# A change to a kernel

A Trainium2 kernel in raw Bass. Each change is traced through the code before it is run; then its result is given, and at the end why.

## The kernel

This version passes the check below. Parts that the changes do not touch are left out, as marked.

~~~python
from contextlib import ExitStack
import concourse.bass as bass
from concourse import mybir
F32 = mybir.dt.float32
BF16 = mybir.dt.bfloat16
ALU = mybir.AluOpType
ACT = mybir.ActivationFunctionType
X = mybir.AxisListType.X
P = 128
BANK = 512
EPS = 1e-5
NORM2_MIN = 1e-24
# ... lines 13 to 15 left out
def hybrid_kernel(nc, x, ln_g, ln_b, in_w, conv_w, conv_b, xproj_w, dt_w, dt_b, A_log, D, out_w,
                  Wqkv, temp, Wout, bout, router_w, w1, w2, out):
    NB, T, C = x.shape
    DI = D.shape[0]
    NS = A_log.shape[0]
    TAPS = conv_w.shape[2]
    PAD = TAPS - 1
    NE, _, FF = w1.shape
    NH = temp.shape[0]
    HD = C // NH
    DH = DI // P
    FC = FF // P
    TB = T // P
    TH = T // BANK
    QB = BANK // P
    NBC = 2 * NS
# ... lines 32 to 35 left out
    with ctx:
        def sb(name, shape, dt=F32):
# ... lines 38 to 40 left out
        def sem(name):
            return ctx.enter_context(nc.semaphore(name))
        ident = sb("ident", [P, P])
# ... lines 44 to 46 left out
        cols = sb("cols", [P, 4 * DH + 2])
        convb, dtw, dtb, Dcol = (cols[:, i * DH:(i + 1) * DH] for i in range(4))
        gcol, bcol = cols[:, 4 * DH:4 * DH + 1], cols[:, 4 * DH + 1:4 * DH + 2]
        convw = sb("convw", [P, DH, TAPS])
        Aneg = sb("Aneg", [P, NS])
        tapw = sb("tapw", [P, TAPS, DI])
        zw = sb("zw", [P, DI])
        xpw = sb("xpw", [P, DH, 1 + NBC])
# ... lines 55 to 61 left out
        xnT = sb("xnT", [P, PAD + T])
        ypost = [sb(f"ypost{i}", [P, DH, T]) for i in range(2)]
        zs = [sb(f"zs{i}", [P, DH, T]) for i in range(2)]
        delta = [sb(f"delta{i}", [P, DH, T]) for i in range(2)]
        du = [sb(f"du{i}", [P, DH, T]) for i in range(2)]
        bcs = sb("bcs", [3 * NBC, 2, T], BF16)
        soft = sb("soft", [P, DH, T])
        xn = soft[:, 0, :].rearrange("p (b c) -> p b c", c=C)
# ... lines 70 to 110 left out
        in_raw = dA[0][:, 0, 0:512].rearrange("p (j c) -> p j c", j=4)
        tap_raw = dA[0][:, 1, :].rearrange("p (k j c) -> p k j c", k=TAPS, j=DH)
        xp_raw = dA[1][0:1 + NBC, 0, 0:DI]
        out_raw = dA[1][:, 1, 0:DI]
        qkv_raw = dA[2][:, 0, 0:C]
        wout_raw = dA[2][:, 0, C:2 * C]
        rout_raw = dA[2][0:NE, 1, 0:C]
        cols_raw = dA[2][0:4 * DH + 2, 1, P:2 * P]
# ... lines 119 to 128 stand in the diff
        ffn_bank = [ps(f"ffn_bank{i}", [P, BANK]) for i in range(3)]
# ... lines 130 to 135 stand in the diff
        taps_scaled = sem("taps_scaled")
        turned = sem("turned")
        turn_kept = sem("turn_kept")
        setup_act = sem("setup_act")
        setup_dve = sem("setup_dve")
        x_loaded = sem("x_loaded")
        xh_loaded = sem("xh_loaded")
        m_dve = sem("m_dve")
        m_act = sem("m_act")
        m_stats = sem("m_stats")
        m_rsqrt = sem("m_rsqrt")
        xn_ready = sem("xn_ready")
        prep_full = sem("prep_full")
        prep_free = sem("prep_free")
        bc_hi = sem("bc_hi")
# ... lines 151 to 157 stand in the diff
        delta_added = sem("delta_added")
        du_ready = sem("du_ready")
        yinit = sem("yinit")
        dA_ready = sem("dA_ready")
        scanned = sem("scanned")
        bc_full = sem("bc_full")
# ... lines 164 to 170 left out
        h_dve = sem("h_dve")
        a_dve = sem("a_dve")
# ... lines 173 to 184 left out
        xr_added = [sem(f"xr_added{i}") for i in range(TH)]
        stored = sem("stored")
        N_LOADS = 16
        BC_USES = 2 * TH * NS
        P_CONV = TH
        P_BC = P_CONV + DH * TH
# ... lines 191 to 196 stand in the diff
        S_QKV, S_LGT, S_PIX, S_AOUT = (6, 8), 9, (10, 11), (12, 13)
        H_SIDE, A_SIDE = 5, 12
        assert GROUPS == 4 and TH * FC * GE == 16
        SLOTS = ["B0", "B1", "B2", "B3", "A0", "A1", "A2", "A3"]
        assert NS == 2 * len(SLOTS)
        def has(i, lag):
# ... lines 203 to 244 left out
        def _(sp):
# ... lines 246 to 260 left out
            for dst, src in loads:
                sp.dma_start(dst, src).then_inc(w_loaded, 16)
# ... lines 263 to 265 left out
            def load(b, i):
                sp.wait_ge(xn_ready, b)
# ... lines 268 to 289 left out
        def _(pool):
# ... lines 291 to 299 left out
            nc.gpsimd.affine_select(out=sel0[:, :], in_=sel0[:, :], compare_op=ALU.not_equal, fill=1.0,
                                    base=0, pattern=[[-1, NBC]], channel_multiplier=1).then_inc(const_made, 1)
# ... lines 302 to 311 left out
            def add_delta(b, q, part):
                if part == 0:
                    pool.wait_ge(soft_ready, b + 1)
                else:
                    pool.wait_ge(delta_added, 16 * (3 * (b - 1) + part))
                if part == 2:
                    pool.wait_ge(rest_signed, b)
                src = soft if part == 1 else du[q]
                nc.gpsimd.dma_start(delta[q][:, :, :], src[:, :, :], accum_op=ALU.add).then_inc(delta_added, 16)
            def sum_states(b, q, n):
# ... lines 322 to 326 left out
                nc.gpsimd.dma_start(ypost[q][:, :, :], hs[n % 2][:, :, :], accum_op=ALU.add).then_inc(hc_added, 16)
            def add_expert(i, f, g, v):
# ... lines 329 to 335 left out
                nc.gpsimd.dma_start(xb[:, half(th), :], wout_tmp[v][:, :, :], accum_op=ALU.add).then_inc(xr_added[th], 16)
# ... lines 337 to 352 left out
        def _(act):
            def rsqrt(dst, src, before, done, use):
                act.wait_ge(before, use + 1)
                nc.scalar.activation(dst, src, ACT.Ln).then_inc(done, 1)
                act.wait_ge(done, use * 2 + 1)
                nc.scalar.activation(dst, dst, ACT.Exp, scale=-0.5).then_inc(done, 1)
# ... lines 359 to 387 stand in the diff
                    last = nc.scalar.activation(delta[q][:, dh, cols], prep_bank[:, :], ACT.Relu,
# ... lines 389 to 400 stand in the diff
                for dh in range(DH):
                    last = nc.scalar.activation(ypost[q][:, dh, :], ypost[q][:, dh, :], ACT.Copy, scale=Dcol[:, dh:dh + 1])
# ... lines 403 to 409 stand in the diff
                ahead = 2 if q == 0 and n < 2 else 3
                if j >= ahead:
                    act.wait_ge(scanned, j - (ahead - 1))
                nc.scalar.activation(dA[(n + q) % 3][:, :, :], delta[q][:, :, :], ACT.Exp,
                                     scale=Aneg[:, n:n + 1]).then_inc(dA_ready, 1)
            def norm_rsqrt(i, k):
                rsqrt(fr[:, :], fq[:, :], f_stats, f_rsqrt, norm_use(i, k))
            def norm_turned(i, k, th):
                act.wait_ge(side_full, side_use(i, S_TURN[k][th]) + 1)
                nc.scalar.activation(turned_tile(i, k)[:, th * BANK:(th + 1) * BANK], side_bank[:, :],
                                     ACT.Copy).then_inc(side_free, 1)
            def route(i, f):
                act.wait_ge(gap_ready, route_use(i, f) + 1)
                nc.scalar.activation(gap[:, :], gap[:, :], ACT.Exp).then_inc(gap_exp, 1)
            def scale_x(b, q):
                act.wait_ge(xh_loaded, 16 * (b + 1))
                for tb in range(TB):
                    last = nc.scalar.activation(xres[b % 3][:, tb, :], xres[b % 3][:, tb, :], ACT.Identity,
                                                scale=xscale[q][:, 0, tb:tb + 1], bias=xscale[q][:, 1, tb:tb + 1])
                last.then_inc(x_scaled, 1)
            def weigh_expert(i, f, g, v):
# ... lines 431 to 438 left out
                for tb in range(QB):
                    last = nc.scalar.activation(wout_tmp[v][:, tb, :], ffn_bank[bank][:, tb * C:(tb + 1) * C], ACT.Copy,
                                                scale=wt[f][:, th * QB + tb, e:e + 1])
                last.then_inc(ffn_free[bank], 1)
# ... lines 443 to 447 left out
            def keep_w(i, th):
                cols = slice(th * BANK, (th + 1) * BANK)
                act.wait_ge(side_full, side_use(i, S_QKV[th]) + 1)
                nc.scalar.activation(wch[:, cols], side_bank[:, :], ACT.Copy)
                nc.scalar.activation(wsq[:, cols], side_bank[:, :], ACT.Square,
                                     accum_out=nrm[:, th:th + 1]).then_inc(side_free, 1)
            def exp_heads(i):
                act.wait_ge(lgt_ready, rows(i, 2) + 1)
                nc.scalar.activation(pi[:, :, :], pi[:, :, :], ACT.Exp).then_inc(pi_exp, 1)
            def keep_pi(i, th):
                if th == 0 and has(i, -1):
                    act.wait_ge(xn_ready, i + 2)
                act.wait_ge(side_full, side_use(i, S_PIX[th]) + 1)
                nc.scalar.activation(piX[:, th * BANK:(th + 1) * BANK], side_bank[:, :], ACT.Copy,
                                     accum_out=sPi[:, th:th + 1]).then_inc(side_free, 1)
            def exp_ln_set():
# ... lines 464 to 491 stand in the diff
            def among(q, i, slot, mslot, pair):
                h, m, p = has(i, 1), has(i, 2), has(i, -1)
                if slot == "B1" and p and pair < TH:
                    prep_turned(i + 1, pair)
                if slot == "B2" and h and pair % 2 == 0:
# ... lines 497 to 507 left out
            def step(q, i):
                h, m, p = has(i, 1), has(i, 2), has(i, -1)
                for s, slot in enumerate(SLOTS):
# ... lines 511 to 556 left out
                    if slot == "A1" and p:
                        prep_raw(i + 1, 1 - q, 1)
                        prep_soft(i + 1, 1 - q)
# ... lines 560 to 569 left out
                                weigh_expert(i, f, g, 2)
                            if not silus and mslot == "A2" and m:
                                norm_turned(i, LN_FFN2, 1)
                        if slot == "A2" and n % 2 == 0 and p:
                            sign_rest(i + 1, 1 - q)
                    if experts:
# ... lines 576 to 581 stand in the diff
                    if slot == "A0" and p:
                        prep_raw(i + 1, 1 - q, 0)
                    if mslot == "A0" and m:
                        exp_heads(i)
                    if mslot == "A1" and m:
                        norm_rsqrt(i, LN_FFN2)
# ... lines 588 to 593 left out
        def _(dve):
            for start in [prep_free, bc_free, side_free] + ffn_free:
                nc.vector.sem_inc(start, 1)
            dve.wait_ge(const_made, 6)
            nc.vector.tensor_copy(sel[:, :], sel0[0:3 * NBC, :]).then_inc(setup_dve, 1)
            class Chain:
                def __init__(self, s):
                    self.s, self.n = s, 0
                def __call__(self, ins):
                    self.n += 1
                    ins.then_inc(self.s, 1)
                    dve.wait_ge(self.s, self.n)
# ... lines 606 to 610 left out
            def stats(step, src, stat, mu, var, t):
                for tb in range(src.shape[1]):
                    last = nc.vector.bn_stats(stat[:, tb, :], src[:, tb, :])
# ... lines 614 to 620 left out
            def prep_stats(step, b):
                dve.wait_ge(x_loaded, 16 * (b + 1))
                stats(step, xt, mstat, mmu[:, :], mvar[:, :], mt[:, 0, :])
                step(nc.vector.tensor_scalar(mvar[:, :], mvar[:, :], 1.0 / C, None, ALU.mult))
                step(nc.vector.tensor_scalar(mq[:, 0, :], mvar[:, :], EPS, None, ALU.add))
                nc.vector.scalar_tensor_tensor(out=mq[:, 1, :], in0=mq[:, 0, :], scalar=EPS, in1=mvar[:, :],
                                               op0=ALU.mult, op1=ALU.add).then_inc(m_stats, 1)
            def prep_norm(step, b, q):
                dve.wait_ge(m_rsqrt, 2 * (b + 1))
                newton(step, mr[:, :, :], mq[:, :, :], mt[:, :, :])
                nc.vector.tensor_scalar(xscale[q][:, 0, :], mr[:, 0, :], 1.0, None, ALU.add)
                step(nc.vector.scalar_tensor_tensor(out=xscale[q][:, 1, :], in0=mmu[:, :], scalar=-1.0, in1=mr[:, 0, :],
                                                    op0=ALU.mult, op1=ALU.mult))
                for tb in range(TB):
                    last = nc.vector.tensor_scalar(xn[:, tb, :], xt[:, tb, :], mmu[:, tb:tb + 1], mr[:, 1, tb:tb + 1],
                                                   ALU.subtract, ALU.mult)
                last.then_inc(xn_ready, 1)
# ... lines 638 to 661 stand in the diff
                j = NS * b + n
                if j >= 2:
                    dve.wait_ge(hc_added, (j - 1) * 16)
                for th in range(TH):
                    cols = slice(th * BANK, (th + 1) * BANK)
                    u = 2 * TH * n + th
                    dve.wait_ge(bc_full, BC_USES * b + u + 1)
                    nc.vector.tensor_tensor(hs[n % 2][:, :, cols], du[q][:, :, cols],
                                            bc_bank[u % 3][:, :].unsqueeze(1).to_broadcast([P, DH, BANK]),
                                            ALU.mult).then_inc(bc_free, 1)
            def scan(b, q, n):
# ... lines 673 to 676 left out
                for dh in range(DH):
                    last = nc.vector.tensor_tensor_scan(h[:, dh, :], dA[(n + q) % 3][:, dh, :], h[:, dh, :], 0.0,
                                                        ALU.mult, ALU.add)
                last.then_inc(scanned, 1)
            def times_c(b, q, n):
                h = hs[n % 2]
                dve.wait_ge(scanned, NS * b + n + 1)
                for th in range(TH):
                    cols = slice(th * BANK, (th + 1) * BANK)
                    u = 2 * TH * n + TH + th
                    dve.wait_ge(bc_full, BC_USES * b + u + 1)
                    nc.vector.tensor_tensor(h[:, :, cols], h[:, :, cols],
                                            bc_bank[u % 3][:, :].unsqueeze(1).to_broadcast([P, DH, BANK]),
                                            ALU.mult).then_inc(bc_free, 1)
            def gate_y(i, q):
                dve.wait_ge(hc_added, rows(i, 1) * NS * 16 + NS * 16)
                for th in range(TH):
                    cols = slice(th * BANK, (th + 1) * BANK)
                    nc.vector.tensor_tensor(ypost[q][:, :, cols], ypost[q][:, :, cols], zs[q][:, :, cols],
                                            ALU.mult).then_inc(gated, 1)
            def residual(i, th):
                use = side_use(i, S_OUT[th]) + 1
                dve.wait_ge(x_scaled, rows(i, 1) + 1)
                dve.wait_ge(side_full, use)
                xb = xres[(i - 1) % 3]
                nc.vector.tensor_tensor(xb[:, half(th), :], xb[:, half(th), :],
                                        side_bank[:, :].rearrange("p (b c) -> p b c", c=C), ALU.add).then_inc(side_free, 1)
                dve.wait_ge(side_free, use + 1)
            def norm_stats(step, src):
                stats(step, src, fstat, fmu[:, :], fvar[:, :], ft[:, :])
                nc.vector.tensor_scalar(fq[:, :], fvar[:, :], 1.0 / C, EPS, ALU.mult, ALU.add).then_inc(f_stats, 1)
            def norm(step, src, i, k):
                dve.wait_ge(f_rsqrt, norm_use(i, k) * 2 + 2)
                newton(step, fr[:, :], fq[:, :], ft[:, :])
                for tb in range(TB):
                    last = nc.vector.tensor_scalar(fn[:, tb, :], src[:, tb, :], fmu[:, tb:tb + 1], fr[:, tb:tb + 1],
                                                   ALU.subtract, ALU.mult)
                last.then_inc(fn_ready, 1)
            def wide(ap):
                return ap.unsqueeze(2).to_broadcast([P, TB, NE])
            def route_top(step, i, f):
                use = side_use(i, S_ROUTE[f]) + 1
# ... lines 719 to 721 left out
                dve.wait_ge(side_full, use)
                nc.vector.tensor_copy(lg[:, :, :], side_bank[:, 0:TB * NE].rearrange("p (b e) -> p b e", e=NE)).then_inc(side_free, 1)
                dve.wait_ge(side_free, use + 1)
# ... lines 725 to 734 left out
                nc.vector.tensor_tensor(gap[:, :], top[:, 1, :], top[:, 0, :], ALU.subtract).then_inc(gap_ready, 1)
            def route_gates(step, i, f):
# ... lines 737 to 742 left out
                nc.vector.tensor_tensor(wt[f][:, :, :], wt[f][:, :, :], mask1[:, :, :], ALU.add).then_inc(routed, 1)
                dve.wait_ge(routed, route_use(i, f) + 1)
            def head_weights(step, i):
# ... lines 746 to 749 left out
                nc.vector.tensor_scalar(hw[:, :], tempmask[:, :], nrmi[:, 0:1], None, ALU.mult).then_inc(headw_ready, 1)
            def head_max(step, i):
                dve.wait_ge(side_full, side_use(i, S_LGT) + 1)
                nc.vector.tensor_copy(pi[:, :, :], side_bank[:, 0:TB * NH].rearrange("p (b h) -> p b h", h=NH)).then_inc(side_free, 1)
                dve.wait_ge(side_free, side_use(i, S_LGT) + 2)
                step(nc.vector.tensor_reduce(pmx[:, :], pi[:, :, :], X, ALU.max))
                nc.vector.tensor_tensor(pi[:, :, :], pi[:, :, :], pmx[:, :].unsqueeze(2).to_broadcast([P, TB, NH]),
                                        ALU.subtract).then_inc(lgt_ready, 1)
            def head_softmax(step, i):
# ... lines 759 to 761 left out
                nc.vector.tensor_tensor(fn[:, :, :].rearrange("p b (h d) -> p b h d", d=HD),
                                        pi[:, :, :].unsqueeze(3).to_broadcast([P, TB, NH, HD]),
                                        prc[:, :].unsqueeze(2).unsqueeze(3).to_broadcast([P, TB, NH, HD]),
                                        ALU.mult).then_inc(pi_ready, 1)
            def weigh(step, i):
                dve.wait_ge(side_free, side_use(i, S_PIX[1]) + 2)
                nc.vector.tensor_tensor(acol[:, 0:1], sPi[:, 0:1], sPi[:, 1:2], ALU.add)
                for th in range(TH):
                    cols = slice(th * BANK, (th + 1) * BANK)
                    last = nc.vector.scalar_tensor_tensor(out=wsq[:, cols], in0=piX[:, cols], scalar=1.0, in1=wsq[:, cols],
                                                          op0=ALU.mult, op1=ALU.mult, accum_out=sPw[:, th:th + 1])
                step(last)
                step(nc.vector.tensor_scalar(acol[:, 0:1], acol[:, 0:1], PI_EPS, None, ALU.add))
                step(nc.vector.reciprocal(acol[:, 1:2], acol[:, 0:1]))
                step(nc.vector.tensor_tensor(acol[:, 2:3], sPw[:, 0:1], sPw[:, 1:2], ALU.add))
                step(nc.vector.tensor_tensor(acol[:, 2:3], acol[:, 2:3], acol[:, 1:2], ALU.mult))
                step(nc.vector.tensor_scalar(acol[:, 2:3], acol[:, 2:3], 1.0, -1.0, ALU.add, ALU.mult))
                step(nc.vector.reciprocal(acol[:, 3:4], acol[:, 2:3]))
                for th in range(TH):
                    cols = slice(th * BANK, (th + 1) * BANK)
                    nc.vector.scalar_tensor_tensor(out=wch[:, cols], in0=wch[:, cols], scalar=acol[:, 3:4],
                                                   in1=piX[:, cols], op0=ALU.mult, op1=ALU.mult).then_inc(att_ready, 1)
            def add_attention(i, xm, th):
                use = side_use(i, S_AOUT[th]) + 1
                dve.wait_ge(side_full, use)
# ... lines 787 to 816 stand in the diff
                xh, xm = xres[(i - 1) % 3], xres[(i - 2) % 3]
                def state(part, n):
                    if has(i, 0):
                        part(i, q, n)
                for s, slot in enumerate(SLOTS):
                    mslot = attention_slot(i, s)
                    n0, n1 = 2 * s, 2 * s + 1
                    if slot == "B0" and p:
                        prep_stats(m_step, i + 1)
                    if mslot == "B3" and m:
                        for th in range(TH):
                            dve.wait_ge(xr_added[th], adds_done(i - 1, 0, GROUPS - 1, GE - TH + th))
                        norm_stats(a_step, xm)
                    if slot == "A0" and p:
                        prep_rest(i + 1, q1, 0)
# ... lines 832 to 868 left out
                    if slot == "A0" and p:
                        prep_low(i + 1, q1, 1)
                    if slot == "A3" and p:
                        prep_du(i + 1, q1)
                    if slot == "B3" and h:
                        route_gates(h_step, i, 0)
# ... lines 875 to 877 left out
                    if mslot == "A0" and m:
                        head_max(a_step, i)
                    if mslot == "A1" and m:
                        add_attention(i, xm, 1)
                        norm_stats(a_step, xm)
                    if mslot == "B3" and m:
                        norm(a_step, xm, i, LN_ATT)
            steps(dve, step)
        @block.tensor
# ... lines 887 to 901 stand in the diff
                prep_slot(b, th)
                for i in range(QB):
                    last = nc.tensor.transpose(prep_bank[:, i * P:(i + 1) * P], xn[:, th * QB + i, :], ident[:, :])
                last.then_inc(prep_full, 1)
            def prep_conv(b, k):
                dh, th = k // TH, k % TH
                prep_slot(b, P_CONV + k)
                for tap in range(TAPS):
                    last = nc.tensor.matmul(prep_bank[:, :], tapw[:, tap, dh * P:(dh + 1) * P],
                                            xnT[:, th * BANK + tap:th * BANK + tap + BANK],
                                            start=(tap == 0), stop=(tap == TAPS - 1))
                last.then_inc(prep_full, 1)
            def prep_z(b, k):
                dh, th = k // TH, k % TH
                prep_slot(b, P_Z + k)
                nc.tensor.matmul(prep_bank[:, :], zw[:, dh * P:(dh + 1) * P], xnT[:, PAD + th * BANK:PAD + (th + 1) * BANK],
                                 start=True, stop=True).then_inc(prep_full, 1)
            def prep_x(b, q, k):
                th = k % TH
                prep_slot(b, P_BC + k)
                for dh in range(DH):
                    w = xpw[:, dh, 1:1 + NBC] if k < TH else xpw[:, dh, 0:1].to_broadcast([P, P])
                    last = nc.tensor.matmul(prep_bank[0:w.shape[1], :], w, ypost[q][:, dh, th * BANK:(th + 1) * BANK],
                                            start=(dh == 0), stop=(dh == DH - 1))
                last.then_inc(prep_full, 1)
            def spread(b, q, n, k):
# ... lines 928 to 934 stand in the diff
            def side_slot(i, s):
                pe.wait_ge(side_free, side_use(i, s) + 1)
            def project(i, q, th):
                pe.wait_ge(gated, rows(i, 1) * TH + (th + 1))
                side_slot(i, S_OUT[th])
                for tb in range(QB):
                    tok = slice((th * QB + tb) * P, (th * QB + tb + 1) * P)
                    for dh in range(DH):
                        last = nc.tensor.matmul(side_bank[:, tb * C:(tb + 1) * C], ypost[q][:, dh, tok], outw[:, dh, :],
                                                start=(dh == 0), stop=(dh == DH - 1))
                last.then_inc(side_full, 1)
            def turn_normed(i, k, th):
                pe.wait_ge(fn_ready, norm_use(i, k) + 1)
                side_slot(i, S_TURN[k][th])
                for tb in range(QB):
                    last = nc.tensor.transpose(side_bank[:, tb * P:(tb + 1) * P], fn[:, th * QB + tb, :], ident[:, :])
                last.then_inc(side_full, 1)
            def logits(i, f):
                side_slot(i, S_ROUTE[f])
                for tb in range(TB):
                    last = nc.tensor.matmul(side_bank[:, tb * NE:(tb + 1) * NE], fnT[f][:, tb * P:(tb + 1) * P], routw[:, :],
                                            start=True, stop=True)
                last.then_inc(side_full, 1)
            def expert_in(i, f, g, u):
# ... lines 959 to 964 left out
                nc.tensor.matmul(ffn_bank[bank][:, :], w1s[:, e, fc * P:(fc + 1) * P],
                                 fnT[f][:, th * BANK:(th + 1) * BANK], start=True, stop=True).then_inc(ffn_full[bank], 1)
            def expert_out(i, f, g, v):
# ... lines 968 to 972 left out
                for tb in range(QB):
                    for fc in range(FC):
                        last = nc.tensor.matmul(ffn_bank[bank][:, tb * C:(tb + 1) * C], hid[:, v, fc, tb * P:(tb + 1) * P],
                                                w2s[:, e, fc, :], start=(fc == 0), stop=(fc == FC - 1))
                last.then_inc(ffn_full[bank], 1)
# ... lines 978 to 981 left out
            def head_logits(i):
                pe.wait_ge(headw_ready, rows(i, 2) + 1)
                side_slot(i, S_LGT)
                for tb in range(TB):
                    last = nc.tensor.matmul(side_bank[:, tb * NH:(tb + 1) * NH], wsq[:, tb * P:(tb + 1) * P], hw[:, :],
                                            start=True, stop=True)
                last.then_inc(side_full, 1)
            def turn_pi(i, th):
                pe.wait_ge(pi_ready, rows(i, 2) + 1)
                side_slot(i, S_PIX[th])
                for tb in range(QB):
                    last = nc.tensor.transpose(side_bank[:, tb * P:(tb + 1) * P], fn[:, th * QB + tb, :], ident[:, :])
                last.then_inc(side_full, 1)
            def project_out(i, th):
                pe.wait_ge(att_ready, rows(i, 2) * TH + (th + 1))
                side_slot(i, S_AOUT[th])
                for tb in range(QB):
                    tok = slice((th * QB + tb) * P, (th * QB + tb + 1) * P)
                    nc.tensor.matmul(side_bank[:, tb * C:(tb + 1) * C], ident[:, 0:1].to_broadcast([P, P]),
                                     boutr[:, :], start=True, stop=False)
# ... lines 1002 to 1015 stand in the diff
                at = (slot, unit)
                if h:
                    if at in (("B0", 6), ("B0", 7)):
                        project(i, q1, unit - 6)
                    if slot == "B2" and unit in (0, 2):
                        turn_normed(i, LN_FFN1, unit // 2)
                    if at == ("B2", 5):
                        logits(i, 0)
                if m:
                    if mslot == "A0" and unit in (0, 2):
                        turn_normed(i, LN_ATT, unit // 2)
                    if mslot == "A0" and unit in (1, 3):
                        qkv(i, unit // 2)
                    if (mslot, unit) == ("A0", 7):
                        head_logits(i)
                    if mslot == "A1" and unit in (1, 2):
                        turn_pi(i, unit - 1)
                    if mslot == "A1" and unit in (5, 6):
                        project_out(i, unit - 5)
                    if mslot == "A2" and unit in (4, 6):
                        turn_normed(i, LN_FFN2, unit // 2 - 2)
                    if (mslot, unit) == ("A2", 7):
                        logits(i, 1)
                if p:
                    if slot == "B1" and unit < TH:
                        prep_turn(i + 1, unit)
                    if at == ("B1", 7):
                        prep_conv(i + 1, 0)
                    if slot == "B2" and unit in (3, 5):
                        prep_conv(i + 1, unit // 2)
                    if at == ("B3", 3):
# ... lines 1047 to 1052 stand in the diff
                        prep_x(i + 1, q1, {3: 1, 7: 2, 2: 3}[unit])
            AHEAD = 1
# ... lines 1055 to 1060 stand in the diff
                    for unit in range(8):
                        ahead = 8 * s + unit + AHEAD
                        uses = range(AHEAD + 1) if ahead == AHEAD else range(ahead, min(ahead + 1, BC_USES))
                        if has(i, 0):
                            for use in uses:
                                spread(i, q, use // (2 * TH), use % (2 * TH))
                        if experts and unit < 4:
                            expert_in(i, f, g, 2 * unit)
                            expert_in(i, f, g, 2 * unit + 1)
                        if experts and unit >= 4:
                            expert_out(i, f, g, unit - 4)
                        chains(q, i, slot, mslot, unit)
# ... lines 1073 to 1075 left out
def kernel(**inputs):
# ... lines 1077 to 1086 left out
    shape = inputs["L0_attn_a_x"].shape
# ... lines 1088 to 1090 left out
~~~

## The check

Each version is built for the chip and then run in the instruction-level simulator with its race detector on. The run must end, and the outputs must be finite and agree with the reference within bounds. A version can fail by a data race, a semaphore race, a deadlock, NaN or inf, wrong values, a read of memory that it has not written, or a refusal by the build. The simulator fills memory that was never written with NaN and refuses most reads of bytes that still belong to an earlier tile.

## Change 1, to the kernel above

~~~diff
--- before.py
+++ after.py
@@ -119,10 +119,10 @@
         sel0 = hs[0][:, 0, 0:NBC]
         headmask = hs[0][:, 1, 0:NH]
         turns = ([(cols_raw, cols[:, :], 4 * DH + 2)]
-                 + [(in_raw[:, DH + j, :], zw[:, j * P:(j + 1) * P], P) for j in range(DH)]
                  + [(tap_raw[:, k, j, :], tapw[:, k, j * P:(j + 1) * P], P)
                     for k in range(TAPS) for j in range(DH)]
                  + [(xp_raw[:, j * P:(j + 1) * P], xpw[:, j, :], 1 + NBC) for j in range(DH)]
+                 + [(in_raw[:, DH + j, :], zw[:, j * P:(j + 1) * P], P) for j in range(DH)]
                  + [(out_raw[:, j * P:(j + 1) * P], outw[:, j, :], P) for j in range(DH)]
                  + [(qkv_raw, qkvw[:, :], P), (wout_raw, woutw[:, :], P), (rout_raw, routw[:, :], NE)])
         bc_bank = [ps(f"bc_bank{i}", [P, BANK]) for i in range(3)]
@@ -130,6 +130,7 @@
         ffn_bank = ffn_bank + bc_bank
         prep_bank = ps("prep_bank", [P, BANK])
         side_bank = ps("side_bank", [P, BANK])
+        head_banks = ffn_bank[0:3] + [side_bank, prep_bank]
         w_loaded = sem("w_loaded")
         experts_loaded = sem("experts_loaded")
         const_made = sem("const_made")
@@ -151,7 +152,12 @@
         bc_rest = sem("bc_rest")
         bc_mid = sem("bc_mid")
         soft_ready = sem("soft_ready")
-        pool_prep = sem("pool_prep")
+        head_full = sem("head_full")
+        head_act = sem("head_act")
+        head_soft = sem("head_soft")
+        head_low = sem("head_low")
+        head_linear = sem("head_linear")
+        head_dve = sem("head_dve")
         soft_one = sem("soft_one")
         delta_ready = sem("delta_ready")
         rest_signed = sem("rest_signed")
@@ -191,6 +197,12 @@
         P_RAW = P_BC + TH
         P_Z = P_RAW + TH
         PREP_USES = P_Z + DH * TH
+        H_CONV, H_RAW, H_BC, H_Z = (2, 4, 3, 5), (6, 8), (7, 9), 10
+        TURNS_FIRST = 1 + TAPS * DH + DH
+        def head_bank(use):
+            return head_banks[use % len(head_banks)]
+        def bc_source(b, th):
+            return head_bank(H_BC[th]) if b == 0 else prep_bank
         LN_FFN1, LN_ATT, LN_FFN2 = range(3)
         S_OUT, S_TURN = (0, 1), ((2, 3), (5, 7), (14, 15))
         S_ROUTE = (4, 16)
@@ -359,29 +371,33 @@
             def prep_rsqrt(b):
                 rsqrt(mr[:, :, :], mq[:, :, :], m_stats, m_rsqrt, b)
             def prep_turned(b, th):
-                act.wait_ge(prep_full, PREP_USES * b + th + 1)
+                act.wait_ge(prep_full, PREP_USES * (b - 1) + th + 1)
                 nc.scalar.activation(xnT[:, PAD + th * BANK:PAD + (th + 1) * BANK], prep_bank[:, :],
                                      ACT.Identity, scale=gcol[:, 0:1], bias=bcol[:, 0:1]).then_inc(prep_free, 1)
             def conv_silu(b, q, k):
                 dh, th = k // TH, k % TH
-                act.wait_ge(prep_full, PREP_USES * b + P_CONV + k + 1)
+                act.wait_ge(prep_full, PREP_USES * (b - 1) + P_CONV + k + 1)
                 nc.scalar.activation(ypost[q][:, dh, th * BANK:(th + 1) * BANK], prep_bank[:, :], ACT.Silu,
                                      bias=convb[:, dh:dh + 1]).then_inc(prep_free, 1)
             def z_silu(b, q, k):
                 dh, th = k // TH, k % TH
-                act.wait_ge(prep_full, PREP_USES * b + P_Z + k + 1)
+                act.wait_ge(prep_full, PREP_USES * (b - 1) + P_Z + k + 1)
                 nc.scalar.activation(zs[q][:, dh, th * BANK:(th + 1) * BANK], prep_bank[:, :],
                                      ACT.Silu).then_inc(prep_free, 1)
             def prep_high(b, q, th):
-                act.wait_ge(prep_full, PREP_USES * b + P_BC + th + 1)
-                nc.scalar.activation(bcs[0:NBC, q, th * BANK:(th + 1) * BANK], prep_bank[0:NBC, :], ACT.Copy).then_inc(bc_hi, 1)
+                if b == 0:
+                    act.wait_ge(head_full, H_BC[th] + 1)
+                else:
+                    act.wait_ge(prep_full, PREP_USES * (b - 1) + P_BC + th + 1)
+                nc.scalar.activation(bcs[0:NBC, q, th * BANK:(th + 1) * BANK], bc_source(b, th)[0:NBC, :],
+                                     ACT.Copy).then_inc(bc_hi, 1)
             def prep_mid(b, q, th):
                 act.wait_ge(bc_rest, TH * b + th + 1)
-                nc.scalar.activation(bcs[NBC:2 * NBC, q, th * BANK:(th + 1) * BANK], prep_bank[0:NBC, :],
+                nc.scalar.activation(bcs[NBC:2 * NBC, q, th * BANK:(th + 1) * BANK], bc_source(b, th)[0:NBC, :],
                                      ACT.Copy).then_inc(bc_mid, 1)
             def prep_raw(b, q, th):
                 cols = slice(th * BANK, (th + 1) * BANK)
-                act.wait_ge(prep_full, PREP_USES * b + P_RAW + th + 1)
+                act.wait_ge(prep_full, PREP_USES * (b - 1) + P_RAW + th + 1)
                 for dh in range(DH):
                     nc.scalar.activation(soft[:, dh, cols], prep_bank[:, :], ACT.Abs,
                                          scale=dtw[:, dh:dh + 1], bias=dtb[:, dh:dh + 1])
@@ -389,12 +405,12 @@
                                                 scale=dtw[:, dh:dh + 1], bias=dtb[:, dh:dh + 1])
                 last.then_inc(prep_free, 1)
             def prep_soft(b, q):
-                act.wait_ge(prep_free, 1 + PREP_USES * b + P_Z)
+                act.wait_ge(prep_free, 1 + PREP_USES * (b - 1) + P_Z)
                 nc.scalar.activation(soft[:, :, :], soft[:, :, :], ACT.Exp, scale=-1.0).then_inc(m_act, 1)
                 act.wait_ge(m_act, b + 1)
                 nc.scalar.activation(du[q][:, :, :], soft[:, :, :], ACT.Ln, bias=1.0).then_inc(soft_ready, 1)
             def sign_rest(b, q):
-                act.wait_ge(soft_one, b + 1)
+                act.wait_ge(soft_one, b)
                 nc.scalar.activation(du[q][:, :, :], du[q][:, :, :], ACT.Copy, scale=-1.0).then_inc(rest_signed, 1)
             def prep_end(b, q):
                 act.wait_ge(du_ready, b + 1)
@@ -403,7 +419,7 @@
                 last.then_inc(yinit, 1)
             def decay(b, q, n):
                 if n == 0 and b == 0:
-                    act.wait_ge(delta_ready, 1)
+                    act.wait_ge(delta_ready, TH)
                 if n == 0 and b > 0:
                     act.wait_ge(delta_added, 48 * b)
                 j = NS * b + n
@@ -464,28 +480,56 @@
                 nc.scalar.preload_act_table_set(EXP_LN)
             def silu_set():
                 nc.scalar.preload_act_table(ACT.Silu)
+            def head_turned(th):
+                act.wait_ge(head_full, th + 1)
+                nc.scalar.activation(xnT[:, PAD + th * BANK:PAD + (th + 1) * BANK], head_bank(th)[:, :],
+                                     ACT.Identity, scale=gcol[:, 0:1], bias=bcol[:, 0:1]).then_inc(head_act, 1)
+            def head_conv_silu(k):
+                dh, th = k // TH, k % TH
+                act.wait_ge(head_full, H_CONV[k] + 1)
+                nc.scalar.activation(ypost[0][:, dh, th * BANK:(th + 1) * BANK], head_bank(H_CONV[k])[:, :], ACT.Silu,
+                                     bias=convb[:, dh:dh + 1]).then_inc(head_act, 1)
+            def head_z_silu(k):
+                dh, th = k // TH, k % TH
+                act.wait_ge(head_full, H_Z + k + 1)
+                nc.scalar.activation(zs[0][:, dh, th * BANK:(th + 1) * BANK], head_bank(H_Z + k)[:, :],
+                                     ACT.Silu).then_inc(head_act, 1)
+            def head_softplus(th):
+                cols = slice(th * BANK, (th + 1) * BANK)
+                act.wait_ge(head_linear, th + 1)
+                nc.scalar.activation(soft[:, :, cols], delta[0][:, :, cols], ACT.Abs).then_inc(head_soft, 1)
+                act.wait_ge(head_soft, 3 * th + 1)
+                expd = nc.scalar.activation(soft[:, :, cols], soft[:, :, cols], ACT.Exp, scale=-1.0)
+                if th == 0:
+                    expd.then_inc(head_soft, 1)
+                    act.wait_ge(head_soft, 2)
+                else:
+                    expd.then_inc(m_act, 1)
+                    act.wait_ge(m_act, 1)
+                logd = nc.scalar.activation(du[0][:, :, cols], soft[:, :, cols], ACT.Ln, bias=1.0)
+                logd.then_inc(head_soft if th == 0 else soft_ready, 1)
             exp_ln_set()
             prep_rsqrt(0)
             act.wait_ge(w_loaded, 16 * N_LOADS)
             nc.scalar.activation(Aneg[:, :], Aneg[:, :], ACT.Exp).then_inc(setup_act, 1)
             act.wait_ge(setup_act, 1)
             nc.scalar.mul(Aneg[:, :], Aneg[:, :], -1.0).then_inc(setup_act, 1)
-            prep_turned(0, 0)
-            prep_turned(0, 1)
+            for k in range(TAPS):
+                for j in range(DH):
+                    last = nc.scalar.activation(tap_raw[:, k, j, :], in_raw[:, j, :], ACT.Copy, scale=convw[:, j, k:k + 1])
+            last.then_inc(taps_scaled, 1)
+            act.wait_ge(turn_kept, 1)
+            head_turned(0)
+            head_turned(1)
             silu_set()
-            for k in range(DH * TH):
-                conv_silu(0, 0, k)
+            for k in (0, 2, 1, 3):
+                head_conv_silu(k)
             exp_ln_set()
+            for th in range(TH):
+                head_softplus(th)
             for th in range(TH):
                 prep_high(0, 0, th)
                 prep_mid(0, 0, th)
-            prep_raw(0, 0, 0)
-            prep_raw(0, 0, 1)
-            prep_soft(0, 0)
-            silu_set()
-            for k in range(DH * TH):
-                z_silu(0, 0, k)
-            exp_ln_set()
             prep_end(0, 0)
             decay(0, 0, 0)
             decay(0, 0, 1)
@@ -576,6 +620,8 @@
                         weigh_expert(i, f, g, 3)
                     if slot == "B1" and p:
                         silu_set()
+                        for k in range(DH * TH if i == 0 else 0):
+                            head_z_silu(k)
                         conv_silu(i + 1, 1 - q, 0)
                     if slot == "B3" and p:
                         prep_high(i + 1, 1 - q, 0)
@@ -638,24 +684,19 @@
             def prep_rest(b, q, th):
                 cols = slice(th * BANK, (th + 1) * BANK)
                 dve.wait_ge(bc_hi, TH * b + th + 1)
-                nc.vector.tensor_tensor(prep_bank[0:NBC, :], prep_bank[0:NBC, :], bcs[0:NBC, q, cols],
+                nc.vector.tensor_tensor(bc_source(b, th)[0:NBC, :], bc_source(b, th)[0:NBC, :], bcs[0:NBC, q, cols],
                                         ALU.subtract).then_inc(bc_rest, 1)
             def prep_low(b, q, th):
                 cols = slice(th * BANK, (th + 1) * BANK)
                 dve.wait_ge(bc_mid, TH * b + th + 1)
-                nc.vector.tensor_tensor(bcs[2 * NBC:3 * NBC, q, cols], prep_bank[0:NBC, :], bcs[NBC:2 * NBC, q, cols],
-                                        ALU.subtract).then_inc(prep_free, 1)
+                nc.vector.tensor_tensor(bcs[2 * NBC:3 * NBC, q, cols], bc_source(b, th)[0:NBC, :],
+                                        bcs[NBC:2 * NBC, q, cols],
+                                        ALU.subtract).then_inc(prep_free if b else head_low, 1)
             def prep_one(b, q):
-                if b == 0:
-                    dve.wait_ge(pool_prep, 1)
-                else:
-                    dve.wait_ge(delta_added, 16 * (3 * (b - 1) + 1))
+                dve.wait_ge(delta_added, 16 * (3 * (b - 1) + 1))
                 nc.vector.tensor_scalar(du[q][:, :, :], soft[:, :, :], 1.0, -1.0, ALU.add, ALU.add).then_inc(soft_one, 1)
             def prep_du(b, q):
-                if b == 0:
-                    dve.wait_ge(delta_ready, 1)
-                else:
-                    dve.wait_ge(delta_added, 48 * b)
+                dve.wait_ge(delta_added, 48 * b)
                 nc.vector.tensor_tensor(du[q][:, :, :], delta[q][:, :, :], ypost[q][:, :, :], ALU.mult).then_inc(du_ready, 1)
                 dve.wait_ge(du_ready, b + 1)
             def times_b(b, q, n):
@@ -787,30 +828,50 @@
                 nc.vector.tensor_tensor(xm[:, half(th), :], xm[:, half(th), :],
                                         side_bank[:, :].rearrange("p (b c) -> p b c", c=C), ALU.add).then_inc(side_free, 1)
                 dve.wait_ge(side_free, use + 1)
-            m_step, h_step, a_step = Chain(m_dve), Chain(h_dve), Chain(a_dve)
+            def keep_turned(first, end):
+                for i in range(first, end):
+                    dst = turns[i][1]
+                    dve.wait_ge(turned, i + 1)
+                    nc.vector.tensor_copy(dst, bc_bank[i % 3][:, 0:dst.shape[-1]]).then_inc(turn_kept, 1)
+            def head_raw(th):
+                cols = slice(th * BANK, (th + 1) * BANK)
+                dve.wait_ge(head_full, H_RAW[th] + 1)
+                for dh in range(DH):
+                    last = nc.vector.tensor_scalar(delta[0][:, dh, cols], head_bank(H_RAW[th])[:, :],
+                                                   dtw[:, dh:dh + 1], dtb[:, dh:dh + 1], ALU.mult, ALU.add)
+                last.then_inc(head_linear, 1)
+            def head_delta(th, between):
+                cols = slice(th * BANK, (th + 1) * BANK)
+                d, e, s = delta[0][:, :, cols], soft[:, :, cols], du[0][:, :, cols]
+                if th == 0:
+                    dve.wait_ge(head_soft, 3)
+                else:
+                    dve.wait_ge(soft_ready, 1)
+                d_step(nc.vector.scalar_tensor_tensor(out=d, in0=d, scalar=0.0, in1=s, op0=ALU.max, op1=ALU.add))
+                between(0)
+                d_step(nc.vector.tensor_scalar(s, e, 1.0, -1.0, ALU.add, ALU.add))
+                between(1)
+                d_step(nc.vector.tensor_tensor(e, e, s, ALU.subtract))
+                between(2)
+                nc.vector.tensor_tensor(d, d, e, ALU.add).then_inc(delta_ready, 1)
+                between(3)
+                dve.wait_ge(delta_ready, th + 1)
+                last = nc.vector.tensor_tensor(du[0][:, :, cols], d, ypost[0][:, :, cols], ALU.mult)
+                if th == TH - 1:
+                    last.then_inc(du_ready, 1)
+                    dve.wait_ge(du_ready, 1)
+            def head_split(k):
+                (prep_rest if k % 2 == 0 else prep_low)(0, 0, k // 2)
+            m_step, h_step, a_step, d_step = Chain(m_dve), Chain(h_dve), Chain(a_dve), Chain(head_dve)
             prep_stats(m_step, 0)
             prep_norm(m_step, 0, 0)
-            dve.wait_ge(w_loaded, 16 * N_LOADS)
+            keep_turned(0, TURNS_FIRST)
             nc.vector.tensor_tensor(tempmask[:, :], tempmask[:, :], headmask[:, :], ALU.mult).then_inc(setup_dve, 1)
-            for k in range(TAPS):
-                for j in range(DH):
-                    last = nc.vector.tensor_scalar(tap_raw[:, k, j, :], in_raw[:, j, :], convw[:, j, k:k + 1],
-                                                   None, ALU.mult)
-            last.then_inc(taps_scaled, 1)
-            for i, (_, dst, _) in enumerate(turns):
-                dve.wait_ge(turned, i + 1)
-                nc.vector.tensor_copy(dst, bc_bank[i % 3][:, 0:dst.shape[-1]]).then_inc(turn_kept, 1)
-            for th in range(TH):
-                prep_rest(0, 0, th)
-                prep_low(0, 0, th)
-            dve.wait_ge(soft_ready, 1)
-            nc.vector.tensor_tensor(delta[0][:, :, :], delta[0][:, :, :], du[0][:, :, :], ALU.add).then_inc(pool_prep, 1)
-            prep_one(0, 0)
-            dve.wait_ge(soft_one, 1)
-            nc.vector.tensor_tensor(soft[:, :, :], soft[:, :, :], du[0][:, :, :], ALU.subtract).then_inc(pool_prep, 1)
-            dve.wait_ge(pool_prep, 2)
-            nc.vector.tensor_tensor(delta[0][:, :, :], delta[0][:, :, :], soft[:, :, :], ALU.add).then_inc(delta_ready, 1)
-            prep_du(0, 0)
+            head_raw(0)
+            keep_turned(TURNS_FIRST, len(turns))
+            head_raw(1)
+            head_delta(0, lambda k: None)
+            head_delta(1, head_split)
             def step(q, i):
                 h, m, p = has(i, 1), has(i, 2), has(i, -1)
                 q1 = 1 - q
@@ -887,15 +948,38 @@
         def _(pe):
             pe.wait_ge(const_made, 6)
             pe.wait_ge(w_loaded, 16 * N_LOADS)
-            pe.wait_ge(taps_scaled, 1)
-            for i, (src, dst, n) in enumerate(turns):
-                if i >= 3:
-                    pe.wait_ge(turn_kept, i - 2)
-                nc.tensor.transpose(bc_bank[i % 3][:, 0:n], src, ident[0:n, 0:n]).then_inc(turned, 1)
-            pe.wait_ge(turn_kept, len(turns))
-            pe.wait_ge(setup_dve, 2)
+            def turn_weights(first, end):
+                for i in range(first, end):
+                    src, dst, n = turns[i]
+                    if i >= 3:
+                        pe.wait_ge(turn_kept, i - 2)
+                    nc.tensor.transpose(bc_bank[i % 3][:, 0:n], src, ident[0:n, 0:n]).then_inc(turned, 1)
+            def head_turn(th):
+                for i in range(QB):
+                    last = nc.tensor.transpose(head_bank(th)[:, i * P:(i + 1) * P], xn[:, th * QB + i, :], ident[:, :])
+                last.then_inc(head_full, 1)
+            def head_conv(k):
+                dh, th = k // TH, k % TH
+                pe.wait_ge(head_act, th + 1)
+                for tap in range(TAPS):
+                    last = nc.tensor.matmul(head_bank(H_CONV[k])[:, :], tapw[:, tap, dh * P:(dh + 1) * P],
+                                            xnT[:, th * BANK + tap:th * BANK + tap + BANK],
+                                            start=(tap == 0), stop=(tap == TAPS - 1))
+                last.then_inc(head_full, 1)
+            def head_x(use, th, w):
+                pe.wait_ge(head_act, TH + (DH * (th + 1)))
+                for dh in range(DH):
+                    last = nc.tensor.matmul(head_bank(use)[0:w[dh].shape[1], :], w[dh],
+                                            ypost[0][:, dh, th * BANK:(th + 1) * BANK],
+                                            start=(dh == 0), stop=(dh == DH - 1))
+                last.then_inc(head_full, 1)
+            def head_z(k):
+                dh, th = k // TH, k % TH
+                nc.tensor.matmul(head_bank(H_Z + k)[:, :], zw[:, dh * P:(dh + 1) * P],
+                                 xnT[:, PAD + th * BANK:PAD + (th + 1) * BANK],
+                                 start=True, stop=True).then_inc(head_full, 1)
             def prep_slot(b, u):
-                pe.wait_ge(prep_free, 1 + PREP_USES * b + u)
+                pe.wait_ge(prep_free, 1 + PREP_USES * (b - 1) + u)
             def prep_turn(b, th):
                 if th == 0:
                     pe.wait_ge(xn_ready, b + 1)
@@ -928,7 +1012,10 @@
                 th, j = k % TH, (n if k < TH else NS + n)
                 u = 2 * TH * n + k
                 if k == 0 and n == 0:
-                    pe.wait_ge(prep_free, 1 + PREP_USES * b + P_RAW)
+                    if b == 0:
+                        pe.wait_ge(head_low, TH)
+                    else:
+                        pe.wait_ge(prep_free, 1 + PREP_USES * (b - 1) + P_RAW)
                 pe.wait_ge(bc_free, 1 + BC_USES * b + max(u - 2, 0))
                 nc.tensor.matmul(bc_bank[u % 3][:, :], sel[:, j:j + 1].to_broadcast([3 * NBC, P]),
                                  bcs[:, q, th * BANK:(th + 1) * BANK], start=True, stop=True).then_inc(bc_full, 1)
@@ -1002,14 +1089,24 @@
                     last = nc.tensor.matmul(side_bank[:, tb * C:(tb + 1) * C], wch[:, tok], woutw[:, :],
                                             start=False, stop=True)
                 last.then_inc(side_full, 1)
+            raw_w = [xpw[:, dh, 0:1].to_broadcast([P, P]) for dh in range(DH)]
+            bc_w = [xpw[:, dh, 1:1 + NBC] for dh in range(DH)]
+            turn_weights(0, 1)
+            pe.wait_ge(xn_ready, 1)
             for th in range(TH):
-                prep_turn(0, th)
-            for k in range(DH * TH):
-                prep_conv(0, k)
-            for k in range(2 * TH):
-                prep_x(0, 0, k)
-            for k in range(DH * TH):
-                prep_z(0, k)
+                head_turn(th)
+            pe.wait_ge(taps_scaled, 1)
+            turn_weights(1, TURNS_FIRST)
+            pe.wait_ge(turn_kept, TURNS_FIRST)
+            for k in (0, 2, 1, 3):
+                head_conv(k)
+            head_x(H_RAW[0], 0, raw_w)
+            turn_weights(TURNS_FIRST, len(turns))
+            head_x(H_BC[0], 0, bc_w)
+            head_x(H_RAW[1], 1, raw_w)
+            head_x(H_BC[1], 1, bc_w)
+            pe.wait_ge(turn_kept, len(turns))
+            pe.wait_ge(setup_dve, 2)
             def chains(q, i, slot, mslot, unit):
                 h, m, p = has(i, 1), has(i, 2), has(i, -1)
                 q1 = 1 - q
@@ -1047,6 +1144,8 @@
                         prep_conv(i + 1, 3)
                     if slot == "A2" and 3 <= unit < 7:
                         prep_z(i + 1, unit - 3)
+                    if slot == "B0" and i == 0 and 3 <= unit < 7:
+                        head_z(unit - 3)
                     if at == ("B3", 7):
                         prep_x(i + 1, q1, 0)
                     if at in (("A0", 3), ("A0", 7), ("A1", 2)):
@@ -1055,6 +1154,7 @@
             def step(q, i):
                 if i == 1:
                     pe.wait_ge(experts_loaded, 32)
+                    pe.wait_ge(head_act, TH + 2 * DH * TH)
                 for s, slot in enumerate(SLOTS):
                     mslot = attention_slot(i, s)
                     f, g, experts = slot_group(i, slot)
~~~

### Trace

1. The diff, hunk by hunk.
 - `turns`: the `zw` entries move behind `xpw`.
 - `head_banks` is five existing banks: ffn 0-2, side, prep.
 - Semaphores: `pool_prep` goes; `head_full`, `head_act`, `head_soft`, `head_low`, `head_linear`, `head_dve` arrive.
 - Constants: `H_CONV`, `H_RAW`, `H_BC`, `H_Z`, `TURNS_FIRST`, `bc_source`.
 - ACT: prep waits count from b-1, `sign_rest` waits `b`, `decay` waits `TH`. New head functions appear, tap scaling arrives, and z's silu moves to step 0 B1.
 - DVE: `prep_rest`/`prep_low` use `bc_source`; b==0 branches go. `keep_turned`, `head_raw` and `head_delta` appear, and the `w_loaded` wait goes.
 - PE: the head is rewritten, the first `spread` waits `head_low`, `head_z` runs in B0, and step 1 waits `head_act`.

2. Sizes: `S_QKV` has two entries indexed by th, so TH=2. `H_CONV` has four entries for DH*TH, so DH=2. `tap_raw` fills T=1024 with TAPS*2*128, so TAPS=4. `TURNS_FIRST` = 1+8+2 = 11, exactly cols, taps, xp; the total is 11+2+2+3 = 18. PREP_USES = 2+4+2+2+4 = 14.

3. Do head uses match the issue order? PE increments `head_full` in the order turn 0, 1, conv k=0, 2, 1, 3, raw0, bc0, raw1, bc1, z0-3. `H_CONV = (2, 4, 3, 5)` gives k=2 use 3 and k=1 use 4. Raw is 6, 8; BC is 7, 9; z is 10-13. Each wait is use+1, so every reader waits for its own write. The Trainium skill's tensor-engine page states that matmuls complete in program order, so the count is unambiguous.

4. Is any bank overwritten early? Use mod 5 names the bank.
 - Use 5 on ffn0 follows use 0: `head_conv(3)` waits `head_act` 2, both turned reads.
 - Use 6 on ffn1 follows use 1: it waits 2+2=4.
 - Use 7 on ffn2 follows use 2, whose silu is count 3; covered by 4.
 - Use 8 on side follows use 3 (count 4), and use 9 on prep follows use 4 (count 5); `head_x` for th=1 waits 6.
 - Use 10 on ffn0 follows use 5 (count 6), already waited.
 - Uses 11, 12, 13 follow raw0, bc0, raw1. `head_z` has no wait of its own. It is issued at B0 unit 3, after the first `spread`, which waits `head_low` TH=2. DVE's second `prep_low` comes after both `head_raw` and both splits, and VectorE is strict FIFO.
 These overwrites are all ordered.

5. Who uses those banks next? The prep bank's last head reader is `prep_low(0,0,1)`, behind `head_low`. `prep_turn(1,0)` waits `prep_free` 1, the start value. Batch 0 never increments it, because of `prep_free if b else head_low`, so `1 + PREP_USES * (b - 1) + u` is right. At b=1, u=13 waits 14; at b=2, u=0 waits 15, after 2+4+2+2+4 releases. Side and ffn banks hold z until ACT reads it; PE at i==1 waits `head_act` 2+8=10, which is 2 turned, 4 conv, 4 z. Whether `slot_group` gives experts at i=0 is left out; the existing `experts_loaded` wait sits at i==1.

6. Weight turning. DVE loses its `w_loaded` wait, yet multiplies `tempmask`. `keep_turned(0, 11)` first waits `turned`, and PE issues transposes only after `w_loaded`, so the loads have landed. ACT scales the taps after its own `w_loaded` wait, with SBUF operands and a [P,1] scale, and PE waits `taps_scaled` before turn 1. `gcol` is covered by `act.wait_ge(turn_kept, 1)`. `head_raw` reads `dtw`, written on DVE itself. Is that a same-engine stale read? It waits `head_full` 7, which PE reaches only after `turn_kept` 11. `zw` is covered by `turn_kept` 18 before the steps.

7. Could the turns deadlock? DVE stops at `head_raw(0)` with 11 kept. PE's raw0 needs `head_act` 4, which needs ACT's conv silus, which need conv k=0 and 2, issued already. Then turn 11 waits 9, turn 13 waits 11, and turn 14 waits 12, while DVE resumes after raw0. bc0 and raw1 follow, then `head_raw(1)` at count 9. No circle forms.

8. Softplus. th=0: Abs makes `head_soft` 1, Exp 2, Ln 3, and DVE waits 3. th=1: Abs makes 4 and ACT waits 3*1+1=4; Exp sets `m_act` 1 and Ln sets `soft_ready` 1. Later `prep_soft(1)` waits `m_act` 2 and `add_delta(1)` waits `soft_ready` 2; both agree. The formula max(x,0)+ln(1+e)+(e-((1+e)-1)) replaces Relu plus the same terms. Each in-place DVE update is separated by `d_step` or `delta_ready`. The `soft`/`xn` alias is safe: ACT writes `soft` only after `head_linear`, which follows `head_full` 7, past both turns. The th=0 and th=1 columns are disjoint while engines overlap.

9. Splits. ACT, after both softplus calls, runs high 0, mid 0, high 1, mid 1. DVE inside `head_delta(1)` runs rest 0, low 0, rest 1, low 1. rest 0 waits `bc_hi` 1, mid 0 `bc_rest` 1, low 0 `bc_mid` 1, high 1 `head_full` 10, and so on. The handshakes alternate and also keep the two engines off the same bank.

10. Remaining counts. `delta_ready` reaches 2, matching `decay`'s TH. `du_ready` 1 comes from the th=1 product, with the th=0 product earlier on the FIFO. `soft_one` now starts with b=1, and `sign_rest` waits `b`. `prep_end(0)` overwrites `ypost[0]` after `du_ready` and after `head_full` 10, so PE has finished reading it.

11. Deferred z. Is `xnT` overwritten before `head_z` reads it? `prep_turned(1,0)` waits `prep_full` 1, from B1 on PE, after `head_z` in B0. ACT reads z after `silu_set()` in B1 under `p`; three-deep row rotation presumes a further row, though NB itself is not printed. `gate_y` at i=1 reads `zs[0]`: it waits for all NS state sums of row 0, which need later `decay` calls issued on ACT after `head_z_silu`. PE needs `head_act` 10 only at step 1, so ACT's wait for `prep_turned` makes no cycle.

12. The riskiest access is `head_z` writing ffn1, ffn2 and side with no wait of its own; `pe.wait_ge(head_low, TH)` in the first `spread` closes it. The next is reuse at step 1, closed by `pe.wait_ge(head_act, TH + 2 * DH * TH)`. No fault is found; aliases in the left-out lines remain unknown. A pass is the forecast.

Verdict before the run: it passes the check (chance of passing: 84 in 100).

### Result

The version passed the check. It also gave the right result on a Trainium2 chip.

## Why change 1 passed

A near version failed with a data race:

~~~text
PsumBankConflict: PSUM bank conflict (core 0): Activation READ(ffn_bank1) and the earlier DVE READ(ffn_bank1) both use PSUM bank 4, partitions 0-31, and nothing orders them: the earlier instruction is DVE instruction #46 and engine Activation is only synchronized with DVE instructions through #43.
[cut]
~~~

From that version to this one:

~~~diff
--- before.py
+++ after.py
@@ -157,4 +157,5 @@
         head_soft = sem("head_soft")
         head_low = sem("head_low")
+        head_linear = sem("head_linear")
         head_dve = sem("head_dve")
         soft_one = sem("soft_one")
@@ -496,9 +497,6 @@
             def head_softplus(th):
                 cols = slice(th * BANK, (th + 1) * BANK)
-                act.wait_ge(head_full, H_RAW[th] + 1)
-                for dh in range(DH):
-                    last = nc.scalar.activation(soft[:, dh, cols], head_bank(H_RAW[th])[:, :], ACT.Abs,
-                                                scale=dtw[:, dh:dh + 1], bias=dtb[:, dh:dh + 1])
-                last.then_inc(head_soft, 1)
+                act.wait_ge(head_linear, th + 1)
+                nc.scalar.activation(soft[:, :, cols], delta[0][:, :, cols], ACT.Abs).then_inc(head_soft, 1)
                 act.wait_ge(head_soft, 3 * th + 1)
                 expd = nc.scalar.activation(soft[:, :, cols], soft[:, :, cols], ACT.Exp, scale=-1.0)
@@ -836,5 +834,5 @@
                     dve.wait_ge(turned, i + 1)
                     nc.vector.tensor_copy(dst, bc_bank[i % 3][:, 0:dst.shape[-1]]).then_inc(turn_kept, 1)
-            def head_linear(th):
+            def head_raw(th):
                 cols = slice(th * BANK, (th + 1) * BANK)
                 dve.wait_ge(head_full, H_RAW[th] + 1)
@@ -842,5 +840,5 @@
                     last = nc.vector.tensor_scalar(delta[0][:, dh, cols], head_bank(H_RAW[th])[:, :],
                                                    dtw[:, dh:dh + 1], dtb[:, dh:dh + 1], ALU.mult, ALU.add)
-                d_step(last)
+                last.then_inc(head_linear, 1)
             def head_delta(th, between):
                 cols = slice(th * BANK, (th + 1) * BANK)
@@ -870,7 +868,7 @@
             keep_turned(0, TURNS_FIRST)
             nc.vector.tensor_tensor(tempmask[:, :], tempmask[:, :], headmask[:, :], ALU.mult).then_inc(setup_dve, 1)
-            head_linear(0)
+            head_raw(0)
             keep_turned(TURNS_FIRST, len(turns))
-            head_linear(1)
+            head_raw(1)
             head_delta(0, lambda k: None)
             head_delta(1, head_split)
~~~

The easiest place to break is the raw delta bank. `H_RAW[0]` is 6, and `head_bank` takes 6 % 5 = 1, which is `ffn_bank1`. In this version only DVE reads it for that use: `head_raw` waits `head_full` 7, runs the `tensor_scalar` for each dh into `delta[0]`, and ends with `last.then_inc(head_linear, 1)`. ACT then takes `ACT.Abs` from `delta[0]` in SBUF behind `act.wait_ge(head_linear, th + 1)`, so that use of the bank has one reading engine and the copy is ordered.

In the near version ACT computed Abs straight from `head_bank(H_RAW[th])`, waiting only for `head_full`. DVE read the same bank behind the same count, and its `d_step(last)` signalled a semaphore on which no printed ACT line waits. The message names an Activation READ and a DVE READ of `ffn_bank1` with nothing ordering them; the instruction lines are not named, so the pair is likely Abs for th=0 and the `tensor_scalar`.

The rule is in the message and in the Trainium skill's PSUM page: two engines on one bank and quadrant must be ordered, reads against reads included. That page has such reads raise `PSUM_COLLISION` on trn2; no run of the near version on a chip is shown.

The shared BC banks stay ordered by the `bc_hi`, `bc_rest`, `bc_mid` handshake.

The trace in hindsight. The nearest steps are 8 and 9. Step 9 checked the two-engine rule for the BC banks, with waits of `bc_hi` 1, `bc_rest` 1, `bc_mid` 1 and `head_full` 10. Step 8 used `head_linear` only for the `soft`/`xn` alias; that each raw use of a bank has a single reading engine was not stated, and step 12 named `head_z` as the riskiest access instead. The pass rests on sound counts, but the risk that the near version met was closed only in passing.

Step 11 presumed a further row, since NB is not printed, and steps 5 and 11 relied on left-out `slot_group` and `rows`. For this configuration the run settles those doubts, and the left-out aliases of step 12.

To carry over. When a change gives a PSUM bank to both ACT and DVE, list every reader of each bank and check that a semaphore orders the two engines, even when both only read. A shared wait on the producing matmul does not order them.
